# A change to a kernel

A Trainium2 kernel in Tile. Each change is traced through the code before it is run; then its result is given, and at the end why.

## The kernel

This version passes the check below. Parts that the changes do not touch are left out, as marked.

~~~python
from contextlib import ExitStack
import numpy as np
import concourse.bass as bass
import concourse.bacc as bacc
import concourse.tile as tile
from concourse import mybir
from concourse.bass_utils import run_bass_kernel_spmd
from concourse.masks import make_identity
F32 = mybir.dt.float32
F32R = mybir.dt.float32r
F16 = mybir.dt.float16
BF = mybir.dt.bfloat16
I32 = mybir.dt.int32
U32 = mybir.dt.uint32
AF = mybir.ActivationFunctionType
ALU = mybir.AluOpType
AX = mybir.AxisListType
PSUM = bass.MemoryType.PSUM
DRAM = bass.MemoryType.DRAM
S = 128
D = 256
H = 16
E = 8
PSC = 32768.0
def bcast_rows(ap, n):
    return bass.AP(tensor=ap.tensor, offset=ap.offset, ap=[[0, n]] + [list(p) for p in ap.ap])
class Ctx:
    pass
def split_weight(nc, k, pool, tmp, w, name, scale=1.0):
    raw = tmp.tile([128, 2, D], F32, name="wraw")
    nc.sync.dma_start(out=raw, in_=w.rearrange("(k p) n -> p k n", p=128))
    hi = pool.tile([128, 2, D], F32R, name=name + "_hi")
    lo = pool.tile([128, 2, D], F32R, name=name + "_lo")
    nc.scalar.activation(hi, raw, AF.Copy, scale=scale)
    nc.vector.scalar_tensor_tensor(lo, raw, scale, hi.bitcast(F32), ALU.mult, ALU.subtract)
    return hi, lo
def mm3(nc, out, pairs, tail=None):
    n = len(pairs) * 3
    i = 0
    for (ah, al), (bh, bl) in pairs:
        for a, b in ((ah, bh), (al, bh), (ah, bl)):
            nc.tensor.matmul(out, a, b, start=(i == 0), stop=(i == n - 1 and tail is None))
# ... lines 43 to 71 stand in the diff
            bq = wp.tile([128, 2], F32, name="bq")
            bk = wp.tile([128, 2], F32, name="bk")
# ... lines 74 to 110 stand in the diff
                nc.sync.dma_start(
# ... lines 112 to 254 stand in the diff
    nc.sync.dma_start(out=k.rw, in_=A[f"L{layer}_router_w"].rearrange("(k p) e -> p k e", p=128))
    if layer == 0:
        k.rb = pool.tile([128, 2, E], F32, name="rb")
        for b in range(2):
            nc.sync.dma_start(out=k.rb[:, b, :], in_=bcast_rows(A["L0_router_b"], 128))
    k.base = pool.tile([128, E], F32, name=f"base{layer}")
    nc.vector.tensor_copy(k.base, k.eoff)
    k.gates = pool.tile([128, k.NB, 2], F32, name=f"gates{layer}")
    k.table = k.dram.tile([k.TBL, 1], I32, name=f"table{layer}")
# ... lines 264 to 307 stand in the diff
        ix[:, :, 0:2].unsqueeze(3).to_broadcast([128, 2, 2, E]),
        ALU.is_equal,
    )
    if layer == 0:
        ed = p.tile([128, 2], F32, name="ed")
        nc.vector.tensor_tensor(ed, mx[:, :, 1], mx[:, :, 0], ALU.subtract)
        nc.scalar.activation(ed, ed, AF.Exp)
        g0 = p.tile([128, 2], F32, name="g0")
        nc.vector.tensor_scalar(g0, ed, 1.0, None, ALU.add)
        nc.vector.reciprocal(g0, g0)
        nc.vector.tensor_scalar(gt[:, :, 0], g0, k.tgf[:, 0:1], None, ALU.mult)
        nc.vector.tensor_tensor(gt[:, :, 1], ed, gt[:, :, 0], ALU.mult)
    else:
        ab = p.tile([128, 2, E], F32, name="ab")
        nc.vector.scalar_tensor_tensor(ab, lg, -1.0, lg, ALU.mult, ALU.max)
        z = p.tile([128, 2, 2], F32, name="z")
        dd = p.tile([128, 2, 2, E], F32, name="dd")
        ff = p.tile([128, 2, 2, E], F32, name="ff")
        kk = p.tile([128, 2, 2, E], F32, name="kk")
        nc.vector.tensor_tensor(
            dd,
            mx[:, :, 0:2].unsqueeze(3).to_broadcast([128, 2, 2, E]),
            lg.unsqueeze(2).to_broadcast([128, 2, 2, E]),
            ALU.subtract,
        )
        nc.vector.tensor_tensor(
            ff,
            ab.unsqueeze(2).to_broadcast([128, 2, 2, E]),
            mx[:, :, 0:2].unsqueeze(3).to_broadcast([128, 2, 2, E]),
            ALU.max,
        )
        nc.vector.scalar_tensor_tensor(kk, ff, 0.02, dd, ALU.mult, ALU.is_ge)
        nc.vector.tensor_tensor(kk[:, :, 1, :], kk[:, :, 1, :], oh[:, :, 0, :], ALU.is_gt)
        ddc = p.tile([128, 2, 2, E], F32, name="ddc")
        nc.vector.tensor_scalar(ddc, dd, 0.0, None, ALU.max)
        nc.scalar.activation(ddc, ddc, AF.Exp, scale=-1.0)
        nc.vector.tensor_tensor(ddc, ddc, kk, ALU.mult)
# ... lines 345 to 362 stand in the diff
    nc.vector.tensor_copy(pos, pf.rearrange("p b c -> p (b c)"))
    for b in range(2):
        for c in range(2):
            nc.gpsimd.indirect_dma_start(
                out=k.table[:, :],
                out_offset=bass.IndirectOffsetOnAxis(ap=pos[:, 2 * b + c:2 * b + c + 1], axis=0),
                in_=k.ids[:, 2 * g + b, c:c + 1],
                in_offset=None,
            )
def blocks_table(tc, k, layer, p):
    nc = tc.nc
    NBLK = k.NBLK
    cnt = p.tile([1, E], I32, name="cnt")
    nc.vector.scalar_tensor_tensor(cnt, k.base[0:1, :], float(k.BLK - 1), k.eoff[0:1, :], ALU.add, ALU.subtract)
    nc.vector.tensor_single_scalar(cnt, cnt, k.SH, ALU.arith_shift_right)
    nb = p.tile([1, E], F32, name="nb")
    nc.vector.tensor_copy(nb, cnt)
    end = p.tile([1, E], F32, name="end")
    nc.vector.tensor_tensor_scan(end, k.one8, nb, 0.0, ALU.mult, ALU.add)
    cmp = p.tile([1, NBLK, E], F32, name="cmp")
    nc.vector.tensor_tensor(
        cmp,
        end.unsqueeze(1).to_broadcast([1, NBLK, E]),
        k.iotab[:, 0, :].unsqueeze(2).to_broadcast([1, NBLK, E]),
        ALU.is_le,
    )
    eb = p.tile([1, NBLK], F32, name="eb")
    nc.vector.tensor_reduce(eb, cmp, AX.X, ALU.add)
    nc.vector.tensor_tensor(cmp, cmp, nb.unsqueeze(1).to_broadcast([1, NBLK, E]), ALU.mult)
    fin = p.tile([1, NBLK], F32, name="fin")
    nc.vector.tensor_reduce(fin, cmp, AX.X, ALU.add)
    nc.vector.scalar_tensor_tensor(fin, fin, -float(k.BLK), k.iotab[:, 1, :], ALU.mult, ALU.add)
    k.bstart = p.tile([1, NBLK], I32, name="bstart")
    nc.vector.scalar_tensor_tensor(k.bstart, eb, float(k.T), fin, ALU.mult, ALU.add)
    k.bexp = p.tile([1, NBLK], I32, name="bexp")
    nc.vector.tensor_scalar(k.bexp, eb, float(E - 1), None, ALU.min)
def experts(tc, k, A, layer, xprev, xout):
    nc = tc.nc
    F = 1024 if layer == 0 else 512
    NF = F // 128
    NU = 8
    BLK, NBLK, NS = k.BLK, k.NBLK, k.BLK // 128
    ET = mybir.EngineType
    with ExitStack() as es:
        def pool(name, bufs, **kw):
            return es.enter_context(tc.tile_pool(name=f"m{layer}{name}", bufs=bufs, **kw))
# ... lines 409 to 412 left out
        xp = pool("x", 2)
        hp = pool("h", 2)
        yp = pool("y", 3)
        psx = pool("psx", 1, space=PSUM)
        psh = pool("psh", 4, space=PSUM)
        psy = pool("psy", 3, space=PSUM)
        blocks_table(tc, k, layer, bp)
        ybuf = k.dram.tile([k.T * 2, D], F32, name=f"ybuf{layer}")
        if layer == 0:
            wu = A["L0_W1"].rearrange("e (k p) f -> e p k f", p=128)
            wd = A["L0_W2"].rearrange("e (c p) d -> e p c d", p=128)
        else:
            wu = A["L1_W_GU"].rearrange("e (k p) f -> e p k f", p=128)
            wd = A["L1_W_D"].rearrange("e (c p) d -> e p c d", p=128)
        class Blk:
            pass
        st = {}
        def issue(i):
            if k.last is None:
# ... lines 432 to 435 left out
        def issue_block(i):
            q = st[i] = Blk()
            se = nc.sync.value_load(k.bexp[0:1, i:i + 1], min_val=0, max_val=E - 1)
            ss = nc.sync.value_load(k.bstart[0:1, i:i + 1], min_val=0, max_val=k.TBL - BLK)
            q.idt = ip.tile([128, NS], I32, name="idt")
            nc.sync.dma_start(out=q.idt, in_=k.table[bass.ds(ss, BLK), :].rearrange("(p s) o -> p (s o)", s=NS))
            if layer == 0:
                q.b1 = ip.tile([128, NF], F32, name="b1")
                nc.sync.dma_start(out=q.b1, in_=A["L0_b1p"][bass.ds(se, 1)].rearrange("e p c -> p (e c)"))
                q.b2 = ip.tile([128, D], F32, name="b2")
                nc.sync.dma_start(out=q.b2, in_=A["L0_b2"][bass.ds(se, 1)].to_broadcast([128, D]))
            q.w1 = wr.tile([128, 2, 1024], F32, name="w1")
            nc.sync.dma_start(out=q.w1, in_=wu[bass.ds(se, 1)].rearrange("e p k f -> p (e k) f"))
            q.w2 = wr.tile([128, NF, D], F32, name="w2")
            k.last = nc.sync.dma_start(out=q.w2, in_=wd[bass.ds(se, 1)].rearrange("e p k f -> p (e k) f")).ins
            q.xg = xp.tile([128, NS, D], F32, name="xg")
            for s in range(NS):
                nc.gpsimd.indirect_dma_start(
                    out=q.xg[:, s, :], out_offset=None, in_=k.xln[:, :],
                    in_offset=bass.IndirectOffsetOnAxis(ap=q.idt[:, s:s + 1], axis=0),
                )
        def split1(i, c):
            q = st[i]
# ... lines 459 to 461 left out
            fs = slice(c * 256, c * 256 + 256)
            nc.scalar.copy(q.w1h[:, :, fs], q.w1[:, :, fs])
            nc.vector.tensor_tensor(q.w1l[:, :, fs], q.w1[:, :, fs], q.w1h[:, :, fs].bitcast(F32), ALU.subtract)
        def split2(i, c):
            q = st[i]
            if c == 0:
                q.w2h = ws.tile([128, NF, D], F32R, name="w2h")
                q.w2l = ws.tile([128, NF, D], F32R, name="w2l")
            n = NF // 4
            fs = slice(c * n, c * n + n)
            nc.scalar.copy(q.w2h[:, fs, :], q.w2[:, fs, :])
            nc.vector.tensor_tensor(q.w2l[:, fs, :], q.w2[:, fs, :], q.w2h[:, fs, :].bitcast(F32), ALU.subtract)
        def xside(i):
            q = st[i]
            q.xh = xp.tile([128, 2, BLK], F32R, name="xh")
            q.xl = xp.tile([128, 2, BLK], F32R, name="xl")
            px = psx.tile([128, 2, BLK], F32, name="px")
            for s in range(NS):
                for j in range(2):
                    nc.tensor.transpose(px[:, j, s * 128:s * 128 + 128], q.xg[:, s, j * 128:j * 128 + 128], k.ident)
            nc.scalar.copy(q.xh, px)
            nc.vector.tensor_tensor(q.xl, px, q.xh.bitcast(F32), ALU.subtract)
        def up(i, c):
            q = st[i]
            if c == 0:
                q.hh = hp.tile([128, NF, BLK], F32R, name="hh")
                q.hl = hp.tile([128, NF, BLK], F32R, name="hl")
            ph = psh.tile([128, 2, BLK], F32, name="ph")
            for j in range(2):
                f = 2 * c + j
                fs = slice(f * 128, f * 128 + 128)
                mm3(nc, ph[:, j, :], [((q.w1h[:, d, fs], q.w1l[:, d, fs]), (q.xh[:, d, :], q.xl[:, d, :])) for d in range(2)])
            q.ph = ph
        def ev1(i, c):
            q = st[i]
            ph = q.ph
            if layer == 0:
                n = 2
                hf = hp.tile([128, n, BLK], F32, name="hf", bufs=3)
                for j in range(2):
                    nc.scalar.activation(hf[:, j, :], ph[:, j, :], AF.Relu, bias=q.b1[:, 2 * c + j:2 * c + j + 1])
            else:
                n = 1
                hf = hp.tile([128, n, BLK], F32, name="hf", bufs=3)
                sg = hp.tile([128, BLK], F32, name="sg")
                nc.scalar.activation(sg, ph[:, 0, :], AF.Silu)
                nc.vector.tensor_tensor(hf[:, 0, :], sg, ph[:, 1, :], ALU.mult)
            q.hf = getattr(q, "hf", {})
            q.hf[c] = hf
        def ev2(i, c):
            q = st[i]
            hf = q.hf.pop(c)
            n = NF // 4
            cs = slice(n * c, n * c + n)
            (nc.vector.tensor_copy if layer == 0 else nc.scalar.copy)(q.hh[:, cs, :], hf)
            nc.vector.tensor_tensor(q.hl[:, cs, :], hf, q.hh[:, cs, :].bitcast(F32), ALU.subtract)
        def down(i, s):
            q = st[i]
            if s == 0:
                q.py = []
                q.ys = yp.tile([128, NS, D], F32, name="ys")
            ss = slice(s * 128, s * 128 + 128)
            py = psy.tile([128, D], F32, name="py")
            q.py.append(py)
            mm3(nc, py, [((q.hh[:, f, ss], q.hl[:, f, ss]), (q.w2h[:, f, :], q.w2l[:, f, :])) for f in range(NF)])
        def store(i, s):
            q = st[i]
            if layer == 0:
                nc.vector.tensor_tensor(q.ys[:, s, :], q.py[s], q.b2, ALU.add)
            else:
                nc.scalar.copy(q.ys[:, s, :], q.py[s])
            ins = nc.gpsimd.indirect_dma_start(
                out=ybuf[:, :],
                out_offset=bass.IndirectOffsetOnAxis(ap=q.idt[:, s:s + 1], axis=0),
# ... lines 536 to 538 left out
            tc.declare_no_dep(ins, group=f"ysc{layer}", reason="the rows of two scatters are disjoint")
            tc.add_to_no_dep_group(f"ysc{layer}", ins)
# ... lines 541 to 546 left out
        with tc.manual_schedule(engines={ET.PE, ET.DVE, ET.Activation}):
            for i in range(NBLK + 1):
# ... lines 549 to 574 left out
                if prev:
                    del st[i - 1]
        cp = pool("c", 4)
        yv = ybuf.rearrange("(t c) d -> t c d", c=2)
        for bi in range(k.NB):
            ts = slice(bi * 128, bi * 128 + 128)
            yt = cp.tile([128, 2, D], F32, name="yt")
            nc.sync.dma_start(out=yt, in_=yv[ts])
            xt = cp.tile([128, D], F32, name="xt")
            nc.scalar.dma_start(out=xt, in_=xprev[bi])
            xo = cp.tile([128, D], F32, name="xo")
            nc.vector.scalar_tensor_tensor(xo, yt[:, 0, :], k.gates[:, bi, 0:1], xt, ALU.mult, ALU.add)
            nc.vector.scalar_tensor_tensor(xo, yt[:, 1, :], k.gates[:, bi, 1:2], xo, ALU.mult, ALU.add)
            nc.sync.dma_start(out=xout[bi], in_=xo)
def consts(tc, k, A, pool):
    nc = tc.nc
    k.T = k.NB * 128
# ... lines 592 to 595 left out
    k.pad = pool.tile([128, n // 128], I32, name="pad")
    nc.gpsimd.memset(k.pad, 2 * k.T)
    k.zrow = pool.tile([2, D], F32, name="zrow")
    nc.gpsimd.memset(k.zrow, 0.0)
    k.iota8 = pool.tile([128, E], F32, name="iota8")
    nc.gpsimd.iota(k.iota8, [[1, E]], base=0, channel_multiplier=0, allow_small_or_imprecise_dtypes=True)
    k.eoff = pool.tile([128, E], F32, name="eoff")
    nc.vector.tensor_scalar(k.eoff, k.iota8, float(k.T), None, ALU.mult)
    k.iotab = pool.tile([1, 2, k.NBLK], F32, name="iotab")
    nc.gpsimd.iota(k.iotab[:, 0, :], [[1, k.NBLK]], base=0, channel_multiplier=0, allow_small_or_imprecise_dtypes=True)
    nc.gpsimd.iota(k.iotab[:, 1, :], [[k.BLK, k.NBLK]], base=0, channel_multiplier=0, allow_small_or_imprecise_dtypes=True)
    k.one8 = pool.tile([1, E], F32, name="one8")
    nc.vector.memset(k.one8, 1.0)
    k.ids = pool.tile([128, k.NB, 2], I32, name="ids")
    nc.gpsimd.iota(k.ids, [[256, k.NB], [1, 2]], base=0, channel_multiplier=2)
    k.ones = pool.tile([128, 128], BF, name="ones")
    nc.vector.memset(k.ones, 1.0)
    k.utri = pool.tile([128, 128], BF, name="utri")
    nc.gpsimd.affine_select(out=k.utri, in_=k.ones, pattern=[[1, 128]], compare_op=ALU.is_gt, fill=0.0, base=0, channel_multiplier=-1)
    k.ident = pool.tile([128, 128], F32, name="ident")
    make_identity(nc, k.ident)
    k.mhalf = pool.tile([128, 4], F32, name="mhalf")
    nc.vector.memset(k.mhalf, -0.5)
    k.tgx = pool.tile([128, 2], F32, name="tgx")
    k.tgf = pool.tile([128, 2], F32, name="tgf")
    nc.sync.dma_start(out=k.tgx, in_=bcast_rows(A["g_xattn"], 128))
    nc.sync.dma_start(out=k.tgf, in_=bcast_rows(A["g_ffn"], 128))
    nc.scalar.activation(k.tgx, k.tgx, AF.Tanh)
    nc.scalar.activation(k.tgf, k.tgf, AF.Tanh)
    cs = pool.tile([128, 128], F32, name="cs")
    nc.vector.memset(cs, 625.0)
    k.causal = pool.tile([128, 128], F32, name="causal")
    nc.gpsimd.affine_select(out=k.causal, in_=cs, pattern=[[-1, 128]], compare_op=ALU.is_ge, fill=1250.0, base=0, channel_multiplier=1)
    k.negdiag = pool.tile([128, 128], F32R, name="negdiag")
    nc.vector.tensor_scalar(k.negdiag, k.ident, -1600000.0, None, ALU.mult)
def body(tc, A, out, NB):
    nc = tc.nc
    k = Ctx()
    k.NB = NB
    with ExitStack() as es:
        const = es.enter_context(tc.tile_pool(name="const", bufs=1))
        k.dram = es.enter_context(tc.tile_pool(name="dram", bufs=1, space=DRAM))
        consts(tc, k, A, const)
        x1 = k.dram.tile([NB, S, D], F32, name="x1d")
# ... lines 640 to 649 stand in the diff
    c = np.ascontiguousarray
    a = {
        "x": g["x"],
        "ctxT": g["ctx_1024"].reshape(-1, D).T,
        "mask": g["mask_BxS2_ik0"],
        "g_xattn": g["g_xattn"],
        "g_ffn": g["g_ffn"],
        "L0_router_w": g["L0_ffn_router_w"],
        "L0_router_b": g["L0_ffn_router_b"],
        "L0_W1": g["L0_ffn_W1"],
        "L0_b1p": g["L0_ffn_b1"].reshape(E, 8, 128).transpose(0, 2, 1),
        "L0_W2": g["L0_ffn_W2"],
        "L0_b2": g["L0_ffn_b2"],
        "L1_W_Q": g["L1_xattn_Wq"],
        "L1_W_K": g["L1_xattn_Wk"],
        "L1_W_V": g["L1_xattn_Wv"],
        "L1_router_w": g["L1_ffn_router_w"].T,
        "L1_W_GU": np.stack(
            [g["L1_ffn_w_gate"].reshape(E, 4, 128, D), g["L1_ffn_w_up"].reshape(E, 4, 128, D)], axis=2
        ).reshape(E, 1024, D).transpose(0, 2, 1),
        "L1_W_D": g["L1_ffn_w_down"].transpose(0, 2, 1),
    }
    for n in ("W_Q", "b_Q", "W_K", "b_K", "W_V", "b_V", "W_O", "b_O"):
        a["L0_" + n] = g["L0_xattn_" + n]
    return {n: c(v) for n, v in a.items()}
def kernel(**inputs):
    arrays = host(inputs)
    NB = arrays["x"].shape[0]
    nc = bacc.Bacc("TRN2", target_bir_lowering=False, num_devices=1)
    A = {
        n: nc.dram_tensor(n, v.shape, mybir.dt.from_np(v.dtype), kind="ExternalInput").ap()
        for n, v in arrays.items()
    }
    out = nc.dram_tensor("out", (NB, S, D), F32, kind="ExternalOutput").ap()
    with tile.TileContext(nc) as tc:
        body(tc, A, out, NB)
    r = run_bass_kernel_spmd(nc, [arrays], core_ids=[0])
    return r.results[0]["out"]
~~~

## The check

Each version is built for the chip and then run in the instruction-level simulator with its race detector on. The run must end, and the outputs must be finite and agree with the reference within bounds. A version can fail by a data race, a semaphore race, a deadlock, NaN or inf, wrong values, a read of memory that it has not written, or a refusal by the build. The simulator fills memory that was never written with NaN and refuses most reads of bytes that still belong to an earlier tile. Tile gives a tile its slot at its first write; tiles of one tag take their slots in the order in which the code first writes them, while other ready work may be reordered; a deadlock over slots is found when the kernel is built.

## Change 1, to the kernel above

~~~diff
--- before.py
+++ after.py
@@ -43,29 +43,32 @@
             i += 1
     if tail is not None:
         nc.tensor.matmul(out, tail[0], tail[1], start=False, stop=True)
-def attention(tc, k, A, layer, xin, xout, after):
+def attention(tc, k, A, layer, xin, xout):
     nc = tc.nc
     NB = k.NB
+    NG = NB // 2
+    ET = mybir.EngineType
+    pre = f"L{layer}_"
     with ExitStack() as es:
         def pool(name, bufs, **kw):
             return es.enter_context(tc.tile_pool(name=f"a{layer}{name}", bufs=bufs, **kw))
         wp = pool("w", 1)
-        pre = f"L{layer}_"
         with tc.tile_pool(name=f"a{layer}tmp", bufs=2) as tmp:
             wq = split_weight(nc, k, wp, tmp, A[pre + "W_Q"], "wq", 0.25)
             wk = split_weight(nc, k, wp, tmp, A[pre + "W_K"], "wk")
             wv = split_weight(nc, k, wp, tmp, A[pre + "W_V"], "wv")
             if layer == 0:
                 wo = split_weight(nc, k, wp, tmp, A[pre + "W_O"], "wo")
-        kin = pool("kin", 2)
-        vp = pool("v", 6)
-        xp = pool("x", 4)
+        cp = pool("c", 2)
+        kp = pool("k", 2)
+        vp = pool("v", 2)
+        xp = pool("x", 6)
         qp = pool("q", 2)
-        pp = pool("p", 2)
+        pp = pool("p", 3)
         sm = pool("s", 4)
         rp = pool("r", 2)
-        psj = pool("psj", 2, space=PSUM)
-        pss = pool("pss", 3, space=PSUM)
+        psj = pool("psj", 3, space=PSUM)
+        pss = pool("pss", 2, space=PSUM)
         pst = pool("pst", 2, space=PSUM)
         psv = pool("psv", 1, space=PSUM)
         if layer == 0:
@@ -74,37 +77,63 @@
             nc.sync.dma_start(out=bq, in_=A["L0_b_Q"].rearrange("(m p) -> p m", p=128))
             nc.sync.dma_start(out=bk, in_=A["L0_b_K"].rearrange("(m p) -> p m", p=128))
             nc.vector.tensor_scalar(bq, bq, 0.25, None, ALU.mult)
-            bv = wp.tile([128, D], F32, name="bv")
-            nc.sync.dma_start(out=bv, in_=bcast_rows(A["L0_b_V"], 128))
+            bv = wp.tile([128, 2], F32, name="bv")
+            nc.sync.dma_start(out=bv, in_=A["L0_b_V"].rearrange("(m p) -> p m", p=128))
+            bvh = wp.tile([128, 2, 128], F32R, name="bvh")
+            bvl = wp.tile([128, 2, 128], F32R, name="bvl")
+            bvb = bv.unsqueeze(2).to_broadcast([128, 2, 128])
+            nc.vector.tensor_copy(bvh, bvb)
+            nc.vector.tensor_tensor(bvl, bvb, bvh.bitcast(F32), ALU.subtract)
+            pb = psj.tile([128, 2, 256], F32, name="pj")
+            mm3(nc, pb[:, 0, :], [((bvh[:, j, :], bvl[:, j, :]), (wo[0][:, j, :], wo[1][:, j, :])) for j in range(2)])
             bo = wp.tile([128, D], F32, name="bo")
             nc.sync.dma_start(out=bo, in_=bcast_rows(A["L0_b_O"], 128))
+            nc.vector.tensor_tensor(bo, bo, pb[:, 0, :], ALU.add)
             nc.vector.tensor_scalar(bo, bo, k.tgx[:, 0:1], None, ALU.mult)
         kbds = []
         for i in range(2):
             t = wp.tile([128, 2, 2, H, S], F32R, name=f"kbd{i}")
-            nc.vector.memset(t.bitcast(F32), 0.0)
+            (nc.vector if i else nc.gpsimd).memset(t.bitcast(F32), 0.0)
             kbds.append(t)
         ctxT = A["ctxT"].rearrange("(k p) t -> p k t", p=128)
-        def kv_side(g):
-            kbd = kbds[g % 2]
-            raw = kin.tile([128, 2, 256], F32, name="craw")
-            nc.sync.dma_start(out=raw, in_=ctxT[:, :, g * 256:(g + 1) * 256])
-            ch = kin.tile([128, 2, 256], F32R, name="ch")
-            cl = kin.tile([128, 2, 256], F32R, name="cl")
-            nc.gpsimd.tensor_copy(ch, raw)
-            nc.gpsimd.tensor_tensor(cl, raw, ch.bitcast(F32), ALU.subtract)
-            pk = psj.tile([128, 2, 256], F32, name="pj")
+        G = [Ctx() for _ in range(NG)]
+        B = [Ctx() for _ in range(NB)]
+        C = [Ctx() for _ in range(4 * NB)]
+        def load_ctx(g):
+            q = G[g]
+            q.craw = cp.tile([128, 2, 256], F32, name="craw")
+            nc.sync.dma_start(out=q.craw, in_=ctxT[:, :, g * 256:(g + 1) * 256])
+            if layer == 1:
+                q.vm = cp.tile([128, 256], I32, name="vm", bufs=3)
+                nc.sync.dma_start(out=q.vm, in_=bcast_rows(A["mask"][2 * g:2 * g + 2].rearrange("b s -> (b s)"), 128))
+        def load_x(g):
+            for b in range(2):
+                n = B[2 * g + b]
+                n.x = xp.tile([128, D], F32, name="x")
+                nc.sync.dma_start(out=n.x, in_=xin[2 * g + b])
+        def ctx_split(g):
+            q = G[g]
+            q.ch = cp.tile([128, 2, 256], F32R, name="ch")
+            q.cl = cp.tile([128, 2, 256], F32R, name="cl")
+            nc.scalar.copy(q.ch, q.craw)
+            nc.gpsimd.tensor_tensor(q.cl, q.craw, q.ch.bitcast(F32), ALU.subtract)
+        def k_mm(g):
+            q = G[g]
+            q.pk = psj.tile([128, 2, 256], F32, name="pj")
             for m in range(2):
                 ms = slice(m * 128, m * 128 + 128)
-                mm3(nc, pk[:, m, :], [((wk[0][:, j, ms], wk[1][:, j, ms]), (ch[:, j, :], cl[:, j, :])) for j in range(2)])
-            khl = kin.tile([128, 2, 2, 256], F32R, name="khl")
+                mm3(nc, q.pk[:, m, :], [((wk[0][:, j, ms], wk[1][:, j, ms]), (q.ch[:, j, :], q.cl[:, j, :])) for j in range(2)])
+        def k_ev(g):
+            q = G[g]
+            kbd = kbds[g % 2]
+            khl = kp.tile([128, 2, 2, 256], F32R, name="khl")
             if layer == 0:
                 for m in range(2):
-                    nc.scalar.activation(khl[:, m, 0, :], pk[:, m, :], AF.Identity, bias=bk[:, m:m + 1])
-                    nc.vector.scalar_tensor_tensor(khl[:, m, 1, :], pk[:, m, :], bk[:, m:m + 1], khl[:, m, 0, :].bitcast(F32), ALU.add, ALU.subtract)
+                    nc.scalar.activation(khl[:, m, 0, :], q.pk[:, m, :], AF.Identity, bias=bk[:, m:m + 1])
+                    nc.vector.scalar_tensor_tensor(khl[:, m, 1, :], q.pk[:, m, :], bk[:, m:m + 1], khl[:, m, 0, :].bitcast(F32), ALU.add, ALU.subtract)
             else:
-                nc.scalar.copy(khl[:, :, 0, :], pk)
-                nc.vector.tensor_tensor(khl[:, :, 1, :], pk, khl[:, :, 0, :].bitcast(F32), ALU.subtract)
+                nc.scalar.copy(khl[:, :, 0, :], q.pk)
+                nc.vector.tensor_tensor(khl[:, :, 1, :], q.pk, khl[:, :, 0, :].bitcast(F32), ALU.subtract)
             for h in range(H):
                 m, j = divmod(h, 8)
                 r = slice(16 * j, 16 * j + 16)
@@ -112,143 +141,241 @@
                     out=kbd[r, :, :, h, :].bitcast(F32),
                     in_=khl[r, m, :, :].rearrange("p l (b s) -> p l b s", b=2).bitcast(F32),
                 )
-            vbs = []
-            for b in range(2):
-                pv = psj.tile([128, 2, 256], F32, name="pj")
-                bs = slice(b * 128, b * 128 + 128)
-                mm3(nc, pv[:, 0, :], [((ch[:, j, bs], cl[:, j, bs]), (wv[0][:, j, :], wv[1][:, j, :])) for j in range(2)])
-                v = vp.tile([128, D], F32, name="v", bufs=2)
-                if layer == 0:
-                    nc.vector.tensor_tensor(v, pv[:, 0, :], bv, ALU.add)
-                else:
-                    nc.scalar.copy(v, pv[:, 0, :])
-                vb = vp.tile([128, H, 49], BF, name="vb")
-                v3 = v.rearrange("p (h d) -> p h d", h=H)
-                r1 = vp.tile([128, H, 16], F32, name="r1", bufs=2)
-                r2 = vp.tile([128, H, 16], F32, name="r2", bufs=2)
-                nc.gpsimd.memset(vb[:, :, 48:49], 1.0)
-                nc.gpsimd.tensor_copy(vb[:, :, 0:16], v3)
-                nc.gpsimd.tensor_tensor(r1, v3, vb[:, :, 0:16], ALU.subtract)
-                nc.gpsimd.tensor_copy(vb[:, :, 16:32], r1)
-                nc.gpsimd.tensor_tensor(r2, r1, vb[:, :, 16:32], ALU.subtract)
-                nc.gpsimd.tensor_copy(vb[:, :, 32:48], r2)
-                vbs.append(vb)
-            return kbd, vbs
-        def q_side(g):
-            vm = None
-            if layer == 1:
-                vm = xp.tile([128, 256], I32, name="vm", bufs=2)
-                nc.scalar.dma_start(out=vm, in_=bcast_rows(A["mask"][2 * g:2 * g + 2].rearrange("b s -> (b s)"), 128))
-            xs, rs = [], xp.tile([128, 2], F32, name="rs")
-            mv = xp.tile([128, 2, 2], F32, name="mv")
-            for b in range(2):
-                x = xp.tile([128, D], F32, name="x")
-                nc.scalar.dma_start(out=x, in_=xin[g * 2 + b])
-                st = xp.tile([128, 6], F32, name="st")
-                nc.vector.bn_stats(st, x)
-                nc.vector.bn_aggr(mv[:, b, :], st)
-                xs.append(x)
+        def v_mm(n):
+            q = G[n // 2]
+            b = B[n]
+            bs = slice(n % 2 * 128, n % 2 * 128 + 128)
+            b.pv = psj.tile([128, 2, 256], F32, name="pj")
+            mm3(nc, b.pv[:, 0, :], [((q.ch[:, j, bs], q.cl[:, j, bs]), (wv[0][:, j, :], wv[1][:, j, :])) for j in range(2)])
+        def v_ev(n):
+            b = B[n]
+            b.vb = vp.tile([128, H, 49], BF, name="vb", bufs=6)
+            p3 = b.pv[:, 0, :].rearrange("p (h d) -> p h d", h=H)
+            r1 = vp.tile([128, H, 16], F32, name="r1")
+            nc.gpsimd.memset(b.vb[:, :, 48:49], 1.0)
+            nc.scalar.copy(b.vb[:, :, 0:16], p3)
+            nc.vector.tensor_tensor(r1, p3, b.vb[:, :, 0:16], ALU.subtract)
+            nc.scalar.copy(b.vb[:, :, 16:32], r1)
+            nc.gpsimd.tensor_tensor(b.vb[:, :, 32:48], r1, b.vb[:, :, 16:32], ALU.subtract)
+        def ln_stats(x, mv):
+            st = xp.tile([128, 6], F32, name="st")
+            nc.vector.bn_stats(st, x)
+            nc.vector.bn_aggr(mv, st)
+        def ln_rs(mv, rs):
             nc.vector.tensor_scalar(rs, mv[:, :, 1], 1e-5, None, ALU.add)
             nc.gpsimd.tensor_tensor(rs, rs, k.mhalf[:, 0:2], ALU.pow)
-            pt = psj.tile([128, 2, 256], F32, name="pj")
+        def x_stats(g):
+            q = G[g]
+            q.mv = xp.tile([128, 2, 2], F32, name="mv")
+            q.rs = xp.tile([128, 2], F32, name="rs")
             for b in range(2):
-                xn = xp.tile([128, D], F32, name="xn")
-                nc.vector.tensor_scalar(xn, xs[b], mv[:, b, 0:1], rs[:, b:b + 1], ALU.subtract, ALU.mult)
+                ln_stats(B[2 * g + b].x, q.mv[:, b, :])
+            ln_rs(q.mv, q.rs)
+        def x_norm(g):
+            q = G[g]
+            q.px = psj.tile([128, 2, 256], F32, name="pj")
+            for b in range(2):
+                n = B[2 * g + b]
+                xn = xp.tile([128, D], F32, name="xn", bufs=3)
+                nc.vector.tensor_scalar(xn, n.x, q.mv[:, b, 0:1], q.rs[:, b:b + 1], ALU.subtract, ALU.mult)
+                if layer == 0:
+                    n.xb = xp.tile([128, D], F32, name="xb")
+                    nc.gpsimd.tensor_tensor(n.xb, n.x, bo, ALU.add)
                 for j in range(2):
-                    nc.tensor.transpose(pt[:, j, b * 128:b * 128 + 128], xn[:, j * 128:j * 128 + 128], k.ident)
-            xh = qp.tile([128, 2, 256], F32R, name="xh")
-            xl = qp.tile([128, 2, 256], F32R, name="xl")
-            nc.scalar.copy(xh, pt)
-            nc.vector.tensor_tensor(xl, pt, xh.bitcast(F32), ALU.subtract)
-            pq = psj.tile([128, 2, 256], F32, name="pj")
+                    nc.tensor.transpose(q.px[:, j, b * 128:b * 128 + 128], xn[:, j * 128:j * 128 + 128], k.ident)
+        def x_ev(g):
+            q = G[g]
+            q.xh = qp.tile([128, 2, 256], F32R, name="xh")
+            q.xl = qp.tile([128, 2, 256], F32R, name="xl")
+            nc.scalar.copy(q.xh, q.px)
+            nc.vector.tensor_tensor(q.xl, q.px, q.xh.bitcast(F32), ALU.subtract)
+        def q_mm(g):
+            q = G[g]
+            q.pq = psj.tile([128, 2, 256], F32, name="pj")
             for m in range(2):
                 ms = slice(m * 128, m * 128 + 128)
-                mm3(nc, pq[:, m, :], [((wq[0][:, j, ms], wq[1][:, j, ms]), (xh[:, j, :], xl[:, j, :])) for j in range(2)])
-            qh = qp.tile([128, 2, 256], F32R, name="qh")
-            ql = qp.tile([128, 2, 256], F32R, name="ql")
+                mm3(nc, q.pq[:, m, :], [((wq[0][:, j, ms], wq[1][:, j, ms]), (q.xh[:, j, :], q.xl[:, j, :])) for j in range(2)])
+        def q_ev(g):
+            q = G[g]
+            q.qh = qp.tile([128, 2, 256], F32R, name="qh")
+            q.ql = qp.tile([128, 2, 256], F32R, name="ql")
             if layer == 0:
                 for m in range(2):
-                    nc.scalar.activation(qh[:, m, :], pq[:, m, :], AF.Identity, bias=bq[:, m:m + 1])
-                    nc.vector.scalar_tensor_tensor(ql[:, m, :], pq[:, m, :], bq[:, m:m + 1], qh[:, m, :].bitcast(F32), ALU.add, ALU.subtract)
+                    nc.scalar.activation(q.qh[:, m, :], q.pq[:, m, :], AF.Identity, bias=bq[:, m:m + 1])
+                    nc.vector.scalar_tensor_tensor(q.ql[:, m, :], q.pq[:, m, :], bq[:, m:m + 1], q.qh[:, m, :].bitcast(F32), ALU.add, ALU.subtract)
             else:
-                nc.scalar.copy(qh, pq)
-                nc.vector.tensor_tensor(ql, pq, qh.bitcast(F32), ALU.subtract)
-            return xs, qh, ql, vm
-        def batch(g, b, kvs, qs):
-            kbd, vbs = kvs
-            xs, qh, ql, vm = qs
-            bs = slice(b * 128, b * 128 + 128)
-            bi = g * 2 + b
-            vb = vbs[b]
-            P = pp.tile([128, H, S], F32, name="P")
-            ph = pp.tile([128, H, S], F16, name="ph")
-            pl = pp.tile([128, H, S], F16, name="pl")
-            att = pp.tile([128, H, 16], F32, name="att")
-            nm = sm.tile([128, H], F32, name="nm")
+                nc.scalar.copy(q.qh, q.pq)
+                nc.vector.tensor_tensor(q.ql, q.pq, q.qh.bitcast(F32), ALU.subtract)
+        def mask(n):
+            b = B[n]
+            b.mk = sm.tile([128, S], F32R, name="mk")
+            vm = G[n // 2].vm[:, n % 2 * 128:n % 2 * 128 + 128]
+            nc.vector.scalar_tensor_tensor(b.mk, vm, -625.0, k.causal, ALU.mult, ALU.add)
+        def score(j):
+            n, c = divmod(j, 4)
+            q, b, e = G[n // 2], B[n], C[j]
+            kbd = kbds[(n // 2) % 2]
+            i = n % 2
+            bs = slice(i * 128, i * 128 + 128)
+            hs = slice(4 * c, 4 * c + 4)
+            m = c // 2
+            e.s = pss.tile([128, 4, S], F32, name="s")
+            tail = None
             if layer == 1:
-                mk = sm.tile([128, S], F32R, name="mk")
-                nc.vector.scalar_tensor_tensor(mk, vm[:, bs], -625.0, k.causal, ALU.mult, ALU.add)
-            for c in range(4):
-                hs = slice(4 * c, 4 * c + 4)
-                m = c // 2
-                s = pss.tile([128, 4, S], F32, name="s")
-                tail = None
-                if layer == 1:
-                    mb = mk[:, :]
-                    mb = bass.AP(tensor=mb.tensor, offset=mb.offset, ap=[list(mb.ap[0]), [0, 4], [1, S]])
-                    tail = (k.negdiag, mb)
-                mm3(nc, s, [((qh[:, m, bs], ql[:, m, bs]), (kbd[:, 0, b, hs, :], kbd[:, 1, b, hs, :]))], tail)
-                nc.vector.tensor_reduce(nm[:, hs], s, AX.X, ALU.max, negate=True)
-                for h in range(4):
-                    nc.scalar.activation(P[:, 4 * c + h, :], s[:, h, :], AF.Exp, bias=nm[:, 4 * c + h:4 * c + h + 1])
-            for c in range(4):
-                hs = slice(4 * c, 4 * c + 4)
-                t = pst.tile([128, 4, S], F32, name="t")
-                for h in range(4):
-                    nc.tensor.transpose(t[:, h, :], P[:, 4 * c + h, :], k.ident)
-                nc.scalar.activation(ph[:, hs, :], t, AF.Copy, scale=PSC)
-                nc.vector.scalar_tensor_tensor(pl[:, hs, :], t, PSC, ph[:, hs, :], ALU.mult, ALU.subtract)
-            for c in range(2):
-                o = psv.tile([128, 8, 49], F32, name="o")
-                for h in range(8):
-                    hh = 8 * c + h
-                    nc.tensor.matmul(o[:, h, :], ph[:, hh, :], vb[:, hh, :], start=True, stop=False)
-                    nc.tensor.matmul(o[:, h, :], pl[:, hh, :], vb[:, hh, :], start=False, stop=True)
-                rz = sm.tile([128, 8], F32, name="rz")
-                nc.vector.reciprocal(rz, o[:, :, 48])
-                os = sm.tile([128, 8, 16], F32, name="os")
-                nc.vector.tensor_reduce(os, o[:, :, 0:48].rearrange("p h (t d) -> p h d t", t=3), AX.X, ALU.add)
-                nc.vector.tensor_tensor(att[:, 8 * c:8 * c + 8, :], os, rz.unsqueeze(2).to_broadcast([128, 8, 16]), ALU.mult)
-            a2 = att.rearrange("p h d -> p (h d)")
-            x1 = xp.tile([128, D], F32, name="x1")
+                tail = (k.negdiag, b.mk.unsqueeze(1).to_broadcast([128, 4, S]))
+            mm3(nc, e.s, [((q.qh[:, m, bs], q.ql[:, m, bs]), (kbd[:, 0, i, hs, :], kbd[:, 1, i, hs, :]))], tail)
+        def smax(j):
+            e = C[j]
+            e.nm = sm.tile([128, 4], F32, name="nm")
+            nc.vector.tensor_reduce(e.nm, e.s, AX.X, ALU.max, negate=True)
+        def sexp(j):
+            e = C[j]
+            e.P = pp.tile([128, 4, S], F32, name="P")
+            for h in range(4):
+                nc.scalar.activation(e.P[:, h, :], e.s[:, h, :], AF.Exp, bias=e.nm[:, h:h + 1])
+        def ptr(j):
+            e = C[j]
+            e.t = pst.tile([128, 4, S], F32, name="t")
+            for h in range(4):
+                nc.tensor.transpose(e.t[:, h, :], e.P[:, h, :], k.ident)
+        def phi(j):
+            e = C[j]
+            e.ph = pp.tile([128, 4, S], F16, name="ph")
+            nc.scalar.activation(e.ph, e.t, AF.Copy, scale=PSC)
+        def plo(j):
+            e = C[j]
+            e.pl = pp.tile([128, 4, S], F16, name="pl")
+            nc.vector.scalar_tensor_tensor(e.pl, e.t, PSC, e.ph, ALU.mult, ALU.subtract)
+        def pvmm(j):
+            n, c = divmod(j, 4)
+            b, e = B[n], C[j]
+            if c % 2 == 0:
+                b.o = psv.tile([128, 8, 49], F32, name="o")
+            for h in range(4):
+                hh = 4 * c + h
+                nc.tensor.matmul(b.o[:, hh % 8, :], e.ph[:, h, :], b.vb[:, hh, :], start=True, stop=False)
+                nc.tensor.matmul(b.o[:, hh % 8, :], e.pl[:, h, :], b.vb[:, hh, :], start=False, stop=True)
+        def comb(n, c):
+            b = B[n]
+            if c == 0:
+                b.att = xp.tile([128, H, 16], F32, name="att", bufs=3)
+            rz = sm.tile([128, 8], F32, name="rz")
+            os = sm.tile([128, 8, 49], F32, name="os")
+            t1 = sm.tile([128, 8, 16], F32, name="t1")
+            nc.scalar.copy(os, b.o)
+            nc.vector.reciprocal(rz, os[:, :, 48])
+            nc.gpsimd.tensor_tensor(t1, os[:, :, 0:16], os[:, :, 16:32], ALU.add)
+            nc.gpsimd.tensor_tensor(t1, t1, os[:, :, 32:48], ALU.add)
+            nc.gpsimd.tensor_tensor(b.att[:, 8 * c:8 * c + 8, :], t1, rz.unsqueeze(2).to_broadcast([128, 8, 16]), ALU.mult)
+        def o_tr(n):
+            b = B[n]
+            a2 = b.att.rearrange("p h d -> p (h d)")
+            b.pa = psj.tile([128, 2, 256], F32, name="pj")
+            for j in range(2):
+                nc.tensor.transpose(b.pa[:, j, 0:128], a2[:, j * 128:j * 128 + 128], k.ident)
+        def o_ev(n):
+            b = B[n]
+            b.ah = qp.tile([128, 2, S], F32R, name="ah")
+            b.al = qp.tile([128, 2, S], F32R, name="al")
+            nc.scalar.copy(b.ah, b.pa[:, :, 0:128])
+            nc.vector.tensor_tensor(b.al, b.pa[:, :, 0:128], b.ah.bitcast(F32), ALU.subtract)
+        def o_mm(n):
+            b = B[n]
+            b.po = psj.tile([128, 2, 256], F32, name="pj")
+            mm3(nc, b.po[:, 0, :], [((b.ah[:, j, :], b.al[:, j, :]), (wo[0][:, j, :], wo[1][:, j, :])) for j in range(2)])
+        def resid(n):
+            b, q = B[n], G[n // 2]
+            b.x1 = xp.tile([128, D], F32, name="x1", bufs=3)
             if layer == 0:
-                pt = psj.tile([128, 2, 256], F32, name="pj")
+                nc.vector.scalar_tensor_tensor(b.x1, b.po[:, 0, :], k.tgx[:, 0:1], b.xb, ALU.mult, ALU.add)
+            else:
+                nc.vector.scalar_tensor_tensor(b.x1, b.att.rearrange("p h d -> p (h d)"), k.tgx[:, 1:2], b.x, ALU.mult, ALU.add)
+            nc.sync.dma_start(out=xout[n], in_=b.x1)
+            if n % 2 == 0:
+                q.mv2 = xp.tile([128, 2, 2], F32, name="mv2", bufs=2)
+                q.rs2 = xp.tile([128, 2], F32, name="rs2", bufs=2)
+            ln_stats(b.x1, q.mv2[:, n % 2, :])
+            nc.vector.tensor_scalar(q.rs2[:, n % 2:n % 2 + 1], q.mv2[:, n % 2, 1:2], 1e-5, None, ALU.add)
+            nc.gpsimd.tensor_tensor(q.rs2[:, n % 2:n % 2 + 1], q.rs2[:, n % 2:n % 2 + 1], k.mhalf[:, 0:1], ALU.pow)
+        def norm2(n):
+            b, q = B[n], G[n // 2]
+            i = n % 2
+            b.xn2 = rp.tile([128, D], F32, name="xn2", bufs=3)
+            nc.vector.tensor_scalar(b.xn2, b.x1, q.mv2[:, i, 0:1], q.rs2[:, i:i + 1], ALU.subtract, ALU.mult)
+            nc.sync.dma_start(
+                out=k.xln[n * 256:(n + 1) * 256, :].rearrange("(p c) d -> p c d", c=2),
+                in_=b.xn2.unsqueeze(1).to_broadcast([128, 2, D]),
+            )
+        def r_tr(g):
+            q = G[g]
+            q.pr = psj.tile([128, 2, 2, 128], F32, name="pj")
+            for b in range(2):
                 for j in range(2):
-                    nc.tensor.transpose(pt[:, j, 0:128], a2[:, j * 128:j * 128 + 128], k.ident)
-                ah = qp.tile([128, 2, S], F32R, name="ah")
-                al = qp.tile([128, 2, S], F32R, name="al")
-                nc.scalar.copy(ah, pt[:, :, 0:128])
-                nc.vector.tensor_tensor(al, pt[:, :, 0:128], ah.bitcast(F32), ALU.subtract)
-                po = psj.tile([128, 2, 256], F32, name="pj")
-                mm3(nc, po[:, 0, :], [((ah[:, j, :], al[:, j, :]), (wo[0][:, j, :], wo[1][:, j, :])) for j in range(2)])
-                xb = xp.tile([128, D], F32, name="xb")
-                nc.gpsimd.tensor_tensor(xb, xs[b], bo, ALU.add)
-                nc.vector.scalar_tensor_tensor(x1, po[:, 0, :], k.tgx[:, 0:1], xb, ALU.mult, ALU.add)
-            else:
-                nc.vector.scalar_tensor_tensor(x1, a2, k.tgx[:, 1:2], xs[b], ALU.mult, ALU.add)
-            nc.sync.dma_start(out=xout[bi], in_=x1)
-            return x1
-        NG = NB // 2
-        kv = {0: kv_side(0)}
-        qs = {0: q_side(0)}
+                    nc.tensor.transpose(q.pr[:, b, j, :], B[2 * g + b].xn2[:, j * 128:j * 128 + 128], k.ident)
+        def r_ev(g):
+            q = G[g]
+            q.xt = rp.tile([128, 2, 2, 128], F32, name="rxt")
+            nc.scalar.copy(q.xt, q.pr)
+        ev = {}
+        def at(s, fn, *a):
+            ev.setdefault(s, []).append((fn, a))
         for g in range(NG):
-            if g + 1 < NG:
-                kv[g + 1] = kv_side(g + 1)
-                qs[g + 1] = q_side(g + 1)
-            x1s = [batch(g, b, kv[g], qs[g]) for b in range(2)]
-            if after is not None:
-                router_scores(tc, k, layer, rp, psj, g, x1s)
-            del kv[g], qs[g]
+            s = 8 * (g - 1)
+            at(s - 6, load_ctx, g)
+            at(s - 4, load_x, g)
+            at(s, ctx_split, g)
+            at(s + 1, k_mm, g)
+            at(s + 2, k_ev, g)
+            at(s + 2, v_mm, 2 * g)
+            at(s + 3, v_ev, 2 * g)
+            at(s + 3, v_mm, 2 * g + 1)
+            at(s + 4, v_ev, 2 * g + 1)
+            at(s + 1, x_stats, g)
+            at(s + 3, x_norm, g)
+            at(s + 4, x_ev, g)
+            at(s + 5, q_mm, g)
+            at(s + 6, q_ev, g)
+            if layer == 1:
+                at(s + 6, mask, 2 * g)
+                at(s + 7, mask, 2 * g + 1)
+            for b in range(2):
+                n = 2 * g + b
+                s1 = 4 * n + 7
+                if layer == 0:
+                    at(s1, o_tr, n)
+                    at(s1 + 1, o_ev, n)
+                    at(s1 + 2, o_mm, n)
+                    s1 += 3
+                at(s1, resid, n)
+                at(s1 + 1, norm2, n)
+            s1 += 2
+            at(s1, r_tr, g)
+            at(s1 + 1, r_ev, g)
+            at(s1 + 2, router_logits, tc, k, layer, rp, psj, G[g], g)
+            at(s1 + 3, router_top, tc, k, layer, rp, psj, G[g], g)
+            at(s1 + 4, router_rank, tc, k, layer, rp, psj, G[g], g)
+            at(s1 + 5, router_place, tc, k, layer, rp, psj, G[g], g)
+        NJ = 4 * NB
+        with tc.manual_schedule():
+            for s in range(min(ev), max(ev) + 1):
+                if 0 <= s - 3 < NJ:
+                    plo(s - 3)
+                if 0 <= s - 1 < NJ:
+                    sexp(s - 1)
+                if 0 <= s < NJ:
+                    score(s)
+                if 0 <= s - 2 < NJ:
+                    ptr(s - 2)
+                    phi(s - 2)
+                if 0 <= s < NJ:
+                    smax(s)
+                todo = ev.get(s, [])
+                for fn, a in todo:
+                    fn(*a)
+                if 0 <= s - 3 < NJ:
+                    pvmm(s - 3)
+                    if (s - 3) % 2 == 1:
+                        comb((s - 3) // 4, (s - 3) % 4 // 2)
 def router_setup(tc, k, A, layer, pool):
     nc = tc.nc
     k.rw = pool.tile([128, 2, E], F32, name=f"rw{layer}")
@@ -264,44 +391,26 @@
     nc.sync.dma_start(out=k.table.rearrange("(p n) o -> p (n o)", p=128), in_=k.pad)
     k.xln = k.dram.tile([2 * k.T + 2, D], F32, name=f"xln{layer}")
     nc.sync.dma_start(out=k.xln[2 * k.T:2 * k.T + 2, :], in_=k.zrow)
-def router_scores(tc, k, layer, p, ps, g, x1s):
-    nc = tc.nc
-    mv = p.tile([128, 2, 2], F32, name="rmv")
-    rs = p.tile([128, 2], F32, name="rrs")
-    for b in range(2):
-        st = p.tile([128, 6], F32, name="rst")
-        nc.vector.bn_stats(st, x1s[b])
-        nc.vector.bn_aggr(mv[:, b, :], st)
-    nc.vector.tensor_scalar(rs, mv[:, :, 1], 1e-5, None, ALU.add)
-    nc.gpsimd.tensor_tensor(rs, rs, k.mhalf[:, 0:2], ALU.pow)
-    pt = ps.tile([128, 2, 2, 128], F32, name="pj")
-    for b in range(2):
-        xn = p.tile([128, D], F32, name="rxn")
-        nc.vector.tensor_scalar(xn, x1s[b], mv[:, b, 0:1], rs[:, b:b + 1], ALU.subtract, ALU.mult)
-        nc.scalar.dma_start(
-            out=k.xln[(2 * g + b) * 256:(2 * g + b + 1) * 256, :].rearrange("(p c) d -> p c d", c=2),
-            in_=xn.unsqueeze(1).to_broadcast([128, 2, D]),
-        )
-        for j in range(2):
-            nc.tensor.transpose(pt[:, b, j, :], xn[:, j * 128:j * 128 + 128], k.ident)
-    xt = p.tile([128, 2, 2, 128], F32, name="rxt")
-    nc.scalar.copy(xt, pt)
-    pl = ps.tile([128, 6, E], F32, name="pj", padded_shape=[128, 64, E])
+def router_logits(tc, k, layer, p, ps, q, g):
+    nc = tc.nc
+    q.pl = ps.tile([128, 6, E], F32, name="pj", padded_shape=[128, 64, E])
     for b in range(2):
         for j in range(2):
-            nc.tensor.matmul(pl[:, b, :], xt[:, b, j, :], k.rw[:, j, :], start=(j == 0), stop=(j == 1))
+            nc.tensor.matmul(q.pl[:, b, :], q.xt[:, b, j, :], k.rw[:, j, :], start=(j == 0), stop=(j == 1))
+def router_top(tc, k, layer, p, ps, q, g):
+    nc = tc.nc
     lg = p.tile([128, 2, E], F32, name="lg")
     if layer == 0:
-        nc.vector.tensor_tensor(lg, pl[:, 0:2, :], k.rb, ALU.add)
+        nc.vector.tensor_tensor(lg, q.pl[:, 0:2, :], k.rb, ALU.add)
     else:
-        nc.vector.tensor_copy(lg, pl[:, 0:2, :])
+        nc.vector.tensor_copy(lg, q.pl[:, 0:2, :])
     mx = p.tile([128, 2, E], F32, name="mx")
     ix = p.tile([128, 2, E], U32, name="ix")
     for b in range(2):
         nc.vector.max(out=mx[:, b, :], in_=lg[:, b, :])
         nc.vector.max_index(ix[:, b, :], mx[:, b, :], lg[:, b, :])
     gt = k.gates[:, 2 * g:2 * g + 2, :]
-    oh = p.tile([128, 2, 2, E], BF, name="oh")
+    oh = q.oh = p.tile([128, 2, 2, E], BF, name="oh")
     nc.vector.tensor_tensor(
         oh,
         k.iota8[:, :].unsqueeze(1).unsqueeze(1).to_broadcast([128, 2, 2, E]),
@@ -345,18 +454,23 @@
         nc.vector.tensor_reduce(z, ddc, AX.X, ALU.add)
         nc.vector.reciprocal(z, z)
         nc.vector.tensor_scalar(gt, z, k.tgf[:, 1:2], None, ALU.mult)
-    cc = p.tile([128, 2, E], BF, name="cc")
+    cc = q.cc = p.tile([128, 2, E], BF, name="cc")
     nc.vector.tensor_tensor(cc, oh[:, :, 0, :], oh[:, :, 1, :], ALU.add)
+def router_rank(tc, k, layer, p, ps, q, g):
+    nc = tc.nc
+    pl, cc = q.pl, q.cc
     nc.tensor.matmul(pl[:, 2, :], k.utri, cc[:, 0, :], start=True, stop=True)
     nc.tensor.matmul(pl[:, 3, :], k.utri, cc[:, 1, :], start=True, stop=False)
     nc.tensor.matmul(pl[:, 3, :], k.ones, cc[:, 0, :], start=False, stop=True)
     nc.tensor.matmul(pl[:, 4, :], k.ones, cc[:, 0, :], start=True, stop=False)
     nc.tensor.matmul(pl[:, 4, :], k.ones, cc[:, 1, :], start=False, stop=True)
+def router_place(tc, k, layer, p, ps, q, g):
+    nc = tc.nc
     pe = p.tile([128, 2, E], F32, name="pe")
-    nc.vector.tensor_tensor(pe, pl[:, 2:4, :], k.base.unsqueeze(1).to_broadcast([128, 2, E]), ALU.add)
-    nc.vector.tensor_tensor(k.base, k.base, pl[:, 4, :], ALU.add)
+    nc.vector.tensor_tensor(pe, q.pl[:, 2:4, :], k.base.unsqueeze(1).to_broadcast([128, 2, E]), ALU.add)
+    nc.vector.tensor_tensor(k.base, k.base, q.pl[:, 4, :], ALU.add)
     pm = p.tile([128, 2, 2, E], F32, name="pm")
-    nc.vector.tensor_tensor(pm, oh, pe.unsqueeze(2).to_broadcast([128, 2, 2, E]), ALU.mult)
+    nc.vector.tensor_tensor(pm, q.oh, pe.unsqueeze(2).to_broadcast([128, 2, 2, E]), ALU.mult)
     pf = p.tile([128, 2, 2], F32, name="pf")
     nc.vector.tensor_reduce(pf, pm, AX.X, ALU.add)
     pos = p.tile([128, 4], I32, name="pos")
@@ -640,10 +754,10 @@
         x2 = k.dram.tile([NB, S, D], F32, name="x2d")
         x3 = k.dram.tile([NB, S, D], F32, name="x3d")
         router_setup(tc, k, A, 0, const)
-        attention(tc, k, A, 0, A["x"], x1, True)
+        attention(tc, k, A, 0, A["x"], x1)
         experts(tc, k, A, 0, x1, x2)
         router_setup(tc, k, A, 1, const)
-        attention(tc, k, A, 1, x2, x3, True)
+        attention(tc, k, A, 1, x2, x3)
         experts(tc, k, A, 1, x3, out)
 def host(inputs):
     g = {n: np.asarray(v) for n, v in inputs.items()}
~~~

### Trace

1. Hunks in order.
   - `attention` drops `after` and adds `NG`, `ET`.
   - Pools: `psj` 2→3, `pss` 3→2, `pst` 2, `psv` 1; `x` 6, `p` 3, `v` 2.
   - The V bias is folded into `bo` through one matmul group in a `pj` tile; one `kbd` memset moves to GpSimd.
   - `kv_side`, `q_side` and `batch` become small stage functions; `ev`/`at` place them at numbered steps; `with tc.manual_schedule():` wraps the emission.
   - `router_scores` splits into `r_tr`, `r_ev`, `router_logits`, `router_top`, `router_rank`, `router_place`; `q.pl`, `q.oh`, `q.cc` are carried between them.
   - The call sites drop the last argument.

2. PSUM size. `psj` 3, `pss` 2, `pst` 2, `psv` 1 give 8 banks. `pj` is [128,2,256] fp32, 2048 bytes; `pr` is [128,2,2,128], also 2048; `pl` is padded to 64·8·4 = 2048; `o` is 8·49·4 = 1568. All eight banks are used and fit.

3. Operand legality. `mm3(nc, pb[:, 0, :], ...)` has stationary `bvh[:, j, :]` [128,128] and moving `wo` [128,256]. Every column of `bvh` is the bias, so every output row is b_V·W_O. This equals adding b_V before attention, because softmax weights sum to one. `nc.vector.tensor_tensor(bo, bo, pb[:, 0, :], ALU.add)` precedes the tgx scale, so the factor is right. In `v_ev` and `comb`, PSUM is read by ScalarE and VectorE only, and the GpSimd lines take `r1`, `b.vb`, `os`, `t1`, `rz`, all SBUF. Each VectorE line has at most one PSUM tensor input. Closed.

4. Do the K blocks get overwritten early? `k_ev(g)` is at step 8(g-1)+2 = 8g-6 and writes `kbds[g % 2]`. The last score of group g-2 is j = 8(g-2)+7, step 8g-9. It precedes in emission, and Tile orders the DMAs after those reads. The off-diagonal zeros stay. Closed.

5. SBUF tags in manual order.
   - `x` (6 slots, two per group): `load_x(g)` at 8g-12; the layer 1 `resid` of batch 2g-5 is at 4(2g-5)+7 = 8g-13. Just in time.
   - `xb` (6): written at 8g-5, group g-3 last read at 8g-10.
   - `vb` (6): `v_ev(2g)` at 8g-5; batch 2g-6 has its last `pvmm` at 4(2g-6)+3+3 = 8g-18.
   - `xn2` (3): batch 2g is written at 8g+11 and read by `r_tr` at 8g+16; the slot is wanted at 8g+23.
   - `qh` (2): group g is written at 8g-2 and read until 8g+7; the next user is at 8g+14.
   - `att` (3): first write at 4n+4, layer 0 read at 4n+7, third successor at 4n+16.
   All hold.

6. The softmax PSUM tags. `score(j)` at j, `sexp(j)` at j+1 before `score(j+1)`: two `s` slots suffice. `t`: `ptr` at j+2, `plo` at j+3 ahead of the next `ptr`. `o`: `comb` copies it in the same step as the odd `pvmm`, before the next even one. Closed.

7. Now tag `pj`, three slots, shared by `pb` ahead of the steps and then by `pk`, `pv`, `px`, `pq`, `pa`, `po`, `pr`, `pl`. Layer 0 times:
   - Prep of group g, base s = 8(g-1): `pk` s+1→s+2, `pv` of 2g s+2→s+3, `pv` of 2g+1 s+3→s+4, `px` s+3→s+4, `pq` s+5→s+6.
   - Batch n: `pa` 4n+7→4n+8, `po` 4n+9→4n+10.
   - Router of g: after the loop s1 = 4(2g+1)+7+3 = 8g+14, plus 2 is 8g+16. `pr` 8g+16→8g+17, `pl` 8g+18→8g+21 (`router_place`).
   Does the sum ever exceed three?

8. First trips. Step -5 (g=0): `v_ev(0)` frees, then `pv` of 1 and `px` are live: two. Step 3 (g=1): `pv`, `px`, no batch output yet (`o_tr(0)` is at 7). Step 11 (g=2): `o_tr(1)` is at 4+7 = 11, so `pa`, `pv` of 5, `px`: three, still enough, since router 0 begins at 16.

9. Steps 17 to 19 with g=3, which exists when NB ≥ 8.
   - Step 17: `r_ev(0)` frees `pr`; `o_mm(2)` takes `po`; `k_mm(3)` takes `pk`. Two live.
   - Step 18, lists appended in order of g: `router_logits(0)` takes `pl` (three), `resid(2)` frees `po`, `k_ev(3)` frees `pk`, `v_mm(6)` takes a slot. Live: `pl`, `pv6`.
   - Step 19: `router_top(0)` reads `pl` but does not end it, because `router_rank` at 20 writes it and `router_place` at 21 reads it. `o_tr(3)`, at 4·3+7 = 19, takes `pa3` (three live). `v_ev(6)` frees `pv6`; `v_mm(7)` takes that slot (`pl`, `pa3`, `pv7`). Then `x_norm(3)` reaches `nc.tensor.transpose(q.px[:, j, ...], ...)`, the first write of a fourth live tile.

10. Can another engine still release a slot while TensorE is held at that transpose? The releases come from:
    - `o_ev(3)`, step 20: `nc.scalar.copy(b.ah, b.pa...)` and a VectorE subtract.
    - `v_ev(7)`, step 20: `nc.scalar.copy(b.vb[:, :, 0:16], p3)` and a VectorE subtract.
    - `router_place(0)`, step 21, behind TensorE's `router_rank(0)` at 20.
    In step 20 the loop emits `ptr(18)` and `phi(18)` before `todo`. ScalarE's `phi(18)` reads `e.t`, which TensorE writes in `ptr(18)`, after the `px` transpose in TensorE's order. So ScalarE stops before both copies. VectorE's `smax(20)` needs `score(20)`, also later on TensorE, so VectorE stops before its subtracts too. All three slots are held behind the held transpose: a cycle.

11. Does the order have leeway? The emission is inside `tc.manual_schedule()` with no engine list, whose evident sense is the written order on every engine. Were TensorE free to run `ptr(18)` and `score(20)` ahead, the cycle would open. The value of NB comes from the input's shape and is not printed, though `ctx_1024` and the eight-step software pipeline suggest many batches. With NB ≤ 6 group 3 does not exist and the peak stays at three.

12. Layer 1, for comparison: s1 ends at 8g+13, so `pr` is at residue 5 to 6 and `pl` at 7 to 2, with no `pa` or `po`. At residue 3 only `pv` and `px` are live; at residue 2 `pl` leaves before `pv` is taken. Three suffice, so only layer 0 is at fault.

13. Weighing. Data flow, legality and the other tags hold. The `pj` tag needs four slots at step 19 of layer 0 and has three, with every release behind the waiting TensorE instruction. This is met at build time, before values or races matter. The forecast is a slot deadlock, with doubt left for a small NB and for freedom inside the manual schedule.

Verdict before the run: it deadlocks (chance of passing: 14 in 100).

### Result

The version deadlocked.

~~~text
DeadlockException: Deadlock detected!
Tile pj_1334 (needed by I-1339, InstMatmult from kernel.py::185) is waiting for a slot of tag 'pj' (without tag= or offset=, a tile's tag is its name) of pool 'a0psj' (bufs=3); all of that tag's slots are held by pj_1213, pj_1317, pj_1327.
If the tiles on a line above must be live at the same time, raise bufs= for their tag or give some of them another tag.
  line 798, in kernel: with tile.TileContext(nc) as tc:
~~~

## Trying a fix

Step 9 of the trace found it: at step 19, `pj_1334` is `px`, first written by the transpose at line 185, while `pj_1213`, `pj_1317` and `pj_1327` match `pl`, `pa` and `pv`. Delaying `x_norm` past their releases in `o_ev` and `v_ev` keeps `bufs=3`.

~~~diff
--- before.py
+++ after.py
@@ -332,5 +332,5 @@
             at(s + 4, v_ev, 2 * g + 1)
             at(s + 1, x_stats, g)
-            at(s + 3, x_norm, g)
+            at(s + 4, x_norm, g)
             at(s + 4, x_ev, g)
             at(s + 5, q_mm, g)
~~~

At step 20, `o_ev(3)` and `v_ev(7)` precede `x_norm(3)`, so `px` joins only `pl`; `x_ev(3)` follows in the same list and `q_mm(3)` stays at 21. Layer 0 now peaks at three `pj` tiles, layer 1 lower. The `xb`, `xn` and `xh` lifetimes still fit, and PSUM stays at eight banks. The remaining risk is a second fault in the large rewrite, hidden because the build stopped here. Chance of passing: 83 in 100.

The patched version passed the check.

The run confirms that moving `x_norm` to `s + 4` cures the slot deadlock and that no second fault stood behind it in the check; the patched version was not run on a chip. `psj` keeps three slots and the printed order stays otherwise as the change wrote it. What it gives up is one step between `x_norm` and `x_ev`, which now share a step. Ending `pl` earlier may be another place to mend.

## Why change 1 failed

The deciding rule, from the check's text and the message, is that a tile waits for a free slot of its tag, so under a fixed order some release must be reachable without anything that stands behind the waiting instruction on its engine, whether directly or through what another engine waits for. Before the change, `router_scores` already had the six-row `pl`, but allocated no `pj` between it and its last read, and attention was not inside `tc.manual_schedule()`.

On a chip. The build stops while the instructions are being ordered, so no program exists and nothing reaches a chip.

The trace in hindsight. Steps 9 and 10 decided it and hold on a recount: the live set at step 19, and the releases at steps 20 and 21 behind the held transpose. The failing build settles both doubts of step 11: group 3 exists, hence NB is at least 8, and the written order inside `tc.manual_schedule()` left no way out. Step 11's reading of that call was a guess, and NB is not printed. Step 12's clearing of layer 1 agrees with the patched version, which passed with three slots there, though with `x_norm` one step later. Step 5's "All hold" covers only the six tags it lists.

To carry over. When stages of several loop trips share one PSUM tag under a fixed schedule, list each tile's first write and last read per step in emission order for a middle trip, and where the tiles fill the slots check that some release can run without anything that stands behind the waiting instruction on its engine. A tile kept alive across stages for a second use counts in every step between.
